# A change to a kernel

A Trainium2 kernel in Tile for eight cores. Each change is traced through the code before it is run; then its result is given, and at the end why.

## The inputs

From the reference program:

~~~python
kernel_name = 'mk_flamingo_gated_d2_seqx_r4_a143e5'
~~~

The reference program's inputs, by name, type and shape, before any split over the cores:

~~~text
x: bfloat16 [8, 256, 1024]
ctx_4096: bfloat16 [8, 256, 1024]
g_xattn: bfloat16 [2]
g_ffn: bfloat16 [2]
L0_xattn_to_q_w: bfloat16 [256, 256]
L0_xattn_to_q_b: bfloat16 [256]
L0_xattn_to_k_w: bfloat16 [256, 256]
L0_xattn_to_k_b: bfloat16 [256]
L0_xattn_proj_k: bfloat16 [1024, 128]
L0_xattn_merge_w: bfloat16 [256, 256]
L0_xattn_merge_b: bfloat16 [256]
L0_xattn_mlp_w1: bfloat16 [512, 512]
L0_xattn_mlp_b1: bfloat16 [512]
L0_xattn_bn_gamma: bfloat16 [512]
L0_xattn_bn_beta: bfloat16 [512]
L0_xattn_bn_mean: bfloat16 [512]
L0_xattn_bn_var: bfloat16 [512]
L0_xattn_mlp_w2: bfloat16 [256, 512]
L0_xattn_mlp_b2: bfloat16 [256]
L0_ffn_identity: bfloat16 [1024, 1024]
L1_ffn_w_gate: bfloat16 [512, 1024]
L1_ffn_s_wgate: bfloat16 [512]
L1_ffn_w_up: bfloat16 [512, 1024]
L1_ffn_s_wup: bfloat16 [512]
L1_ffn_w_down: bfloat16 [1024, 512]
L1_ffn_s_wdown: bfloat16 [1024]
L1_ffn_inv_gate: bfloat16 [1024]
L1_ffn_inv_up: bfloat16 [1024]
L1_ffn_inv_inter: bfloat16 [512]
~~~

## The kernel

This version passes the check below. Parts that the changes do not touch are left out, as marked.

~~~python
from contextlib import ExitStack
import concourse.tile as tile
from concourse import mybir
BF = mybir.dt.bfloat16
F16 = mybir.dt.float16
F32 = mybir.dt.float32
AF = mybir.ActivationFunctionType
ALU = mybir.AluOpType
AX = mybir.AxisListType
MAGIC = 12582912.0
def input_shard_spec():
    ax = ("core_a", "core_b", "hbm")
    return {"x": (ax, None, None), "ctx_4096": (ax, None, None)}
def kernel(tc, ins, outs):
    nc = tc.nc
    out = outs[0]
    V, S, G, T = nc.vector, nc.scalar, nc.gpsimd, nc.tensor
    with (
        tc.sbuf_pool(name="const", bufs=1) as cp,
        tc.psum_pool(name="ps", bufs=2) as pp,
        tc.sbuf_pool(name="resid", bufs=1) as xp,
        tc.sbuf_pool(name="small", bufs=2) as sp,
        ExitStack() as es,
    ):
        l0 = ExitStack()
        wp = l0.enter_context(tc.sbuf_pool(name="work", bufs=1))
        rp = l0.enter_context(tc.sbuf_pool(name="rot", bufs=2))
        def psA(name, dt=F32, shape=(128, 1024)):
# ... lines 29 to 48 stand in the diff
            for g in range(2):
                S.dma_start(out=vr1[2 * i + g:2 * i + g + 1, :].rearrange("o (h d) -> o h d", d=16), in_=src[g:g + 1])
        mrg = wp.tile([128, 2, 256], BF, name="mrg")
        nc.sync.dma_start(out=mrg[:], in_=ins["L0_xattn_merge_w"].rearrange("(t p) n -> p t n", p=128))
        w1T = wp.tile([128, 4, 512], BF, name="w1T")
        nc.sync.dma_start_transpose(out=w1T[:], in_=ins["L0_xattn_mlp_w1"][:, :])
        vr2 = wp.tile([32, 128], BF, name="vr2")
        G.memset(vr2[:], 0.0)
        r = 0
        vcol = {}
        for nm, n in (("bn_var", 4), ("mlp_b1", 4), ("bn_gamma", 4), ("bn_beta", 4), ("bn_mean", 4), ("mlp_b2", 2), ("merge_b", 2)):
            nc.sync.dma_start(out=vr2[r:r + n, :], in_=ins["L0_xattn_" + nm][:].rearrange("(t p) -> t p", p=128))
            vcol[nm] = r
            r += n
        ctx_bf = wp.tile([128, 2, 1024], BF, name="ctx_bf")
        nc.sync.dma_start(out=ctx_bf[:], in_=ins["ctx_4096"][0].rearrange("(t p) n -> p t n", p=128))
        w2T = wp.tile([128, 4, 256], BF, name="w2T")
        nc.sync.dma_start_transpose(out=w2T[:], in_=ins["L0_xattn_mlp_w2"][:, :])
        idT = cp.tile([128, 8, 1024], BF, name="idT")
        nc.sync.dma_start_transpose(out=idT[:], in_=ins["L0_ffn_identity"][:, :])
        def bc(nm, n):
            t = cp.tile([128, n], BF, name="bc_" + nm)
            nc.sync.dma_start(out=t[:], in_=ins["L1_ffn_" + nm][:].partition_broadcast(128))
            return t
        igB, iuB, iiB = bc("inv_gate", 1024), bc("inv_up", 1024), bc("inv_inter", 512)
        sgB, suB, sdB = bc("s_wgate", 512), bc("s_wup", 512), bc("s_wdown", 1024)
        wgT = cp.tile([128, 8, 512], BF, name="wgT")
        nc.sync.dma_start_transpose(out=wgT[:], in_=ins["L1_ffn_w_gate"][:, :])
        wuT = cp.tile([128, 8, 512], BF, name="wuT")
        nc.sync.dma_start_transpose(out=wuT[:], in_=ins["L1_ffn_w_up"][:, :])
        wdT = cp.tile([128, 4, 1024], BF, name="wdT")
        nc.sync.dma_start_transpose(out=wdT[:], in_=ins["L1_ffn_w_down"][:, :])
        nhalf = cp.tile([128, 4], F32, name="nhalf")
        G.memset(nhalf[:], -0.5)
        ones = cp.tile([128, 128], F32, name="ones")
        G.memset(ones[:], 1.0)
        onb = cp.tile([128, 128], BF, name="onb")
        G.memset(onb[:], 1.0)
        idf = cp.tile([128, 128], F32, name="idf")
        G.affine_select(out=idf[:], in_=ones[:], pattern=[[-1, 128]], compare_op=ALU.is_equal, fill=0.0, base=0, channel_multiplier=1)
        idb = cp.tile([128, 128], BF, name="idb")
        G.tensor_copy(idb[:], idf[:])
        pm0 = cp.tile([128, 2, 4], F32, name="pm0")
        G.affine_select(out=pm0[:], in_=ones[:, 0:8].rearrange("p (a b) -> p a b", a=2), pattern=[[-16, 2], [-32, 4]], compare_op=ALU.is_ge, fill=0.0, base=0, channel_multiplier=1)
        pm1 = cp.tile([128, 2, 4], F32, name="pm1")
        G.affine_select(out=pm1[:], in_=pm0[:], pattern=[[16, 2], [32, 4]], compare_op=ALU.is_ge, fill=0.0, base=15, channel_multiplier=-1)
        sj0 = cp.tile([128, 4, 4], F32, name="sj0")
# ... lines 96 to 101 stand in the diff
        S.activation(tg[:], gx[:], AF.Tanh)
        S.preload_act_table_set("natural_log_exp_and_others")
        def coefs(m, ve, tag):
            rs = sp.tile([128, 1], F32, name="rs", tag="rs" + tag)
            G.tensor_tensor(rs[:], ve, nhalf[:, 0:1], op=ALU.pow)
# ... lines 107 to 114 stand in the diff
                V.bn_stats(st[:, hf, :], x_bf[ct][:, hf * 512:hf * 512 + 512])
# ... lines 116 to 153 stand in the diff
        for ct in range(2):
            for j in range(8):
# ... lines 156 to 161 stand in the diff
        vbl = wp.tile([128, 2, 4, 2, 32], F16, name="vbl")
        G.memset(vbh[:], 0.0)
        G.memset(vbl[:], 0.0)
# ... lines 165 to 189 stand in the diff
        onB = wp.tile([128, 2, 32], F16, name="onB")
        G.memset(onB[:], 0.0)
        G.memset(onB[:, 0, 0:16], 1.0)
        G.memset(onB[:, 1, 16:32], 1.0)
        mpad = [wp.tile([128, 4, 32], BF, name=f"mpad{i}") for i in range(4)]
        for t in mpad:
            G.memset(t[:], 0.0)
        idh = cp.tile([128, 128], F16, name="idh")
        G.tensor_copy(idh[:], idf[:])
        bd32 = cp.tile([128, 128], F16, name="bd32")
        G.memset(bd32[:], 0.0)
        for i in range(4):
            G.memset(bd32[32 * i:32 * i + 32, 32 * i:32 * i + 32], 1.0)
        kvB = cp.tile([128, 2, 128], F16, name="kvB")
        G.memset(kvB[:], 0.0)
        mTs = wp.tile([128, 1024], BF, name="mTs")
        def rowmax(hf):
            for i in range(4):
                nt = 4 * hf + i
                mp = mpad[i]
                nsl = slice(nt * 128, nt * 128 + 128)
                for rr in range(2):
                    p = psA("s1")
                    for g in range(2):
                        for r2 in range(2):
                            r = 2 * rr + r2
                            T.matmul(p[:, r2 * 512 + g * 256:r2 * 512 + g * 256 + 256], qh[32 * r:32 * r + 32, g, nsl],
                                     kbh[32 * r:32 * r + 32, g].rearrange("p a k -> p (a k)"), start=True, stop=True)
                    V.tensor_reduce(mp[:, 2 * rr:2 * rr + 2, 0:4], p[:].rearrange("p (r j k) -> p r j k", r=2, j=4), axis=AX.X, op=ALU.max)
                    yield
            tp = psA("mtp", BF, (128, 4, 128))
            for i in range(4):
                T.transpose(tp[:, i, :], mpad[i][:].rearrange("p r j -> p (r j)"), idb[:])
            V.tensor_copy(mTs[:, hf * 512:hf * 512 + 512], tp[:].rearrange("p a b -> p (a b)"))
            yield
        wbh = wp.tile([128, 2, 512], F16, name="wbh")
        wbl = wp.tile([128, 2, 512], F16, name="wbl")
# ... lines 227 to 233 stand in the diff
            S.copy(vc[:], v2p[:])
            vcb = cp.tile([128, 32], BF, name="vcb")
            S.copy(vcb[:], v2p[:])
            def col(nm, i=0, n=1):
                return vc[:, vcol[nm] + i:vcol[nm] + i + n]
# ... lines 239 to 249 stand in the diff
            G.tensor_tensor(bs[:], t4[:], col("bn_gamma", 0, 4), op=ALU.mult)
# ... lines 251 to 257 stand in the diff
            G.tensor_tensor(bb[:], bb[:], bs[:], op=ALU.mult)
            G.tensor_tensor(bb[:], bb[:], col("bn_beta", 0, 4), op=ALU.add)
# ... lines 260 to 266 stand in the diff
                V.tensor_reduce(nm[:], ctx_bf[:, ct, :], axis=AX.X, op=ALU.max, negate=True)
# ... lines 268 to 278 stand in the diff
                kr = sp.tile([128, 1], F32, name="kr", tag="kr")
                V.reciprocal(kr[:], ks[:])
                G.tensor_tensor(kr[:], kr[:], tg[:, 1:2], op=ALU.mult)
# ... lines 282 to 321 stand in the diff
                    mf = rp.tile([128, 512], F32, name="mf", tag="mf")
# ... lines 323 to 336 stand in the diff
            hh = rp.tile([128, 4, 512], F16, name="hh", tag="hh")
# ... lines 338 to 362 stand in the diff
        def drive(*gens):
            gens = list(gens)
            while gens:
                for g in list(gens):
# ... lines 367 to 378 stand in the diff
        gp = es.enter_context(tc.sbuf_pool(name="gather", bufs=1, reuse_waits="tile"))
        def sums_coefs(st, tag):
            a = sp.tile([128, 2], F32, name="a", tag="sa" + tag)
            V.tensor_reduce(a[:], st[:], axis=AX.X, op=ALU.add)
            V.tensor_scalar_mul(a[:], a[:], 1.0 / 1024)
            nv = sp.tile([128, 1], F32, name="nv", tag="nv" + tag)
            V.scalar_tensor_tensor(nv[:], a[:, 0:1], a[:, 0:1], a[:, 1:2], ALU.mult, ALU.subtract)
            V.tensor_scalar(nv[:], nv[:], -1.0, 1e-5, ALU.mult, ALU.add)
            return coefs(a[:, 0:1], nv[:], tag)
        def stream(ct):
            sfx = str(ct)
            x2 = x1[ct]
            sls = [slice(0, 512), slice(512, 1024)]
            rs, nb = sums_coefs(s1[ct], "1")
            xn = rp.tile([128, 1024], F16, name="xn", tag="xn")
            S.activation(xn[:], x1[ct][:], AF.Identity, bias=nb[:], scale=rs[:])
            yield
            tp = psC("tp", (128, 1024), F16)
            for j in range(8):
                T.transpose(tp[:, j * 128:j * 128 + 128], xn[:, j * 128:j * 128 + 128], idh[:])
            xnT = rp.tile([128, 8, 128], F16, name="xnT", tag="xnT")
            S.copy(xnT[:].rearrange("p a b -> p (a b)"), tp[:])
            yield
            st2 = sp.tile([128, 2, 2], F32, name="st2", tag="st2")
            ip = psA("ip")
            for hf, sl in enumerate(sls):
                for j in range(8):
                    T.matmul(ip[:, sl], xnT[:, j, :], idT[:, j, sl], start=j == 0, stop=j == 7)
                V.scalar_tensor_tensor(x2[:, sl], ip[:, sl], tg[:, 2:3], x2[:, sl], ALU.mult, ALU.add, accum_out=st2[:, 0, hf:hf + 1])
                sq = rp.tile([128, 512], BF, name="sq", tag="sq")
                S.activation(sq[:], x2[:, sl], AF.Square, accum_out=st2[:, 1, hf:hf + 1])
            yield
            rs, nb = sums_coefs(st2, "2")
            yb = rp.tile([128, 1024], BF, name="yb", tag="yb")
            S.activation(yb[:], x2[:], AF.Identity, bias=nb[:], scale=rs[:])
            yield
            tp = psC("tpy", (128, 1024), BF)
            for j in range(8):
                T.transpose(tp[:, j * 128:j * 128 + 128], yb[:, j * 128:j * 128 + 128], idb[:])
            my = sp.tile([128, 32], BF, name="my", tag="my")
            V.tensor_reduce(my[:], tp[:].rearrange("p (g c) -> p g c", c=32), axis=AX.X, op=ALU.max)
            yield
            mr = rp.tile([128, 32, 32], BF, name="mr", tag="mr")
            G.tensor_copy(mr[:], my[:].unsqueeze(2).to_broadcast([128, 32, 32]))
            mrv = mr[:].rearrange("p (j g) c -> p j (g c)", j=8)
            mps = psA("mps")
            for j in range(8):
                T.matmul(mps[:, j * 128:j * 128 + 128], mrv[:, j, :], idb[:], start=True, stop=True)
            yield
            df = rp.tile([128, 1024], F32, name="df", tag="f32a")
            V.scalar_tensor_tensor(df[:], x2[:], rs[:], mps[:], ALU.mult, ALU.subtract)
            e = rp.tile([128, 1024], F16, name="e", tag="e")
            S.activation(e[:], df[:], AF.Exp, bias=nb[:])
            yield
            dp = psA("dp")
            for sl in sls:
                T.matmul(dp[:, sl], bd32[:], e[:, sl], start=True, stop=True)
            rc = rp.tile([128, 1024], F32, name="rc", tag="rc")
            S.activation(rc[:], dp[:], AF.Ln)
            S.activation(rc[:], rc[:], AF.Exp, scale=-1.0)
            yield
            op = psA("op")
            for sl in sls:
                T.matmul(op[:, sl], kvB[:, ct, :], e[:, sl], start=True, stop=True)
            x3 = x2
            st3 = sp.tile([128, 2, 2], F32, name="st3", tag="st3")
            V.tensor_tensor(rc[:], op[:], rc[:], op=ALU.mult)
            for hf, sl in enumerate(sls):
                V.scalar_tensor_tensor(x3[:, sl], rc[:, sl], 1.0, x2[:, sl], ALU.mult, ALU.add, accum_out=st3[:, 0, hf:hf + 1])
                sq = rp.tile([128, 512], BF, name="sq", tag="sq")
                S.activation(sq[:], x3[:, sl], AF.Square, accum_out=st3[:, 1, hf:hf + 1])
            yield
            rs, nb = sums_coefs(st3, "3")
            z = rp.tile([128, 1024], BF, name="z", tag="z")
            S.activation(z[:], x3[:], AF.Identity, bias=nb[:], scale=rs[:])
            yield
            def quant(src, inv, n, tag):
                xs = rp.tile([128, n], F32, name="xs", tag="xs")
                V.tensor_tensor(xs[:], src[:], inv[:], op=ALU.mult)
                am = sp.tile([128, 1], F32, name="am", tag="am" + tag)
                V.tensor_reduce(am[:], xs[:], axis=AX.X, op=ALU.max, apply_absolute_value=True)
                sc = sp.tile([128, 1], F32, name="sc", tag="sc" + tag)
                V.tensor_scalar(sc[:], am[:], 1.0 / 127.0, 1e-8, ALU.mult, ALU.max)
                ri = sp.tile([128, 1], F32, name="ri", tag="ri" + tag)
                V.reciprocal(ri[:], sc[:])
                V.tensor_scalar(xs[:], xs[:], ri[:], MAGIC, ALU.mult, ALU.add)
                qb = rp.tile([128, n], BF, name="qb", tag="qb")
                V.tensor_scalar_add(qb[:], xs[:], -MAGIC)
                return qb, sc
            def flip(qb, n, tag):
                tp = psC("tq", (128, n), BF)
                for j in range(n // 128):
                    T.transpose(tp[:, j * 128:j * 128 + 128], qb[:, j * 128:j * 128 + 128], idb[:])
                qT = rp.tile([128, n // 128, 128], BF, name="qT", tag="qT")
                S.copy(qT[:].rearrange("p a b -> p (a b)"), tp[:])
                return qT
            qg = quant(z, igB, 1024, "g")
            yield
            gT = flip(qg[0], 1024, "g")
            qu = quant(z, iuB, 1024, "u")
            yield
            uT = flip(qu[0], 1024, "u")
            res = []
            for qT, sc, w, sw, tag in ((gT, qg[1], wgT, sgB, "g"), (uT, qu[1], wuT, suB, "u")):
                p = psC("gp" + tag)
                for j in range(8):
                    T.matmul(p[:], qT[:, j, :], w[:, j, :], start=j == 0, stop=j == 7)
                o = rp.tile([128, 512], F32, name="o" + tag, tag="o" + tag)
                V.scalar_tensor_tensor(o[:], p[:], sc[:], sw[:], ALU.mult, ALU.mult)
                res.append(o)
                if tag == "g":
                    sg = rp.tile([128, 512], F32, name="sg", tag="sg")
                    V.tensor_scalar_max(sg[:], o[:], -43.0)
                    S.activation(sg[:], sg[:], AF.Exp, scale=-1.0)
                    S.activation(sg[:], sg[:], AF.Ln, bias=1.0)
                    S.activation(sg[:], sg[:], AF.Exp, scale=-1.0)
                    V.tensor_tensor(o[:], o[:], sg[:], op=ALU.mult)
                yield
            ga, up = res
            V.tensor_tensor(ga[:], ga[:], up[:], op=ALU.mult)
            ib = rp.tile([128, 512], BF, name="ib", tag="ib")
            V.tensor_scalar(ib[:], ga[:], 10.0, -10.0, ALU.min, ALU.max)
            qi, si = quant(ib, iiB, 512, "i")
            tsi = sp.tile([128, 1], F32, name="tsi", tag="tsi")
            V.tensor_tensor(tsi[:], si[:], tg[:, 3:4], op=ALU.mult)
            yield
            iT = flip(qi, 512, "i")
            fp = psA("fp")
            mine = gp.tile([128, 1024], BF, name="mine" + sfx)
            for sl in sls:
                for j in range(4):
                    T.matmul(fp[:, sl], iT[:, j, :], wdT[:, j, sl], start=j == 0, stop=j == 3)
                fo = rp.tile([128, 512], F32, name="fo", tag="fo")
                V.scalar_tensor_tensor(fo[:], fp[:, sl], tsi[:], sdB[:, sl], ALU.mult, ALU.mult)
                V.tensor_tensor(mine[:, sl], fo[:], x3[:, sl], op=ALU.add)
                yield
# ... lines 515 to 519 left out
            nc.sync.dma_start(out=out[:, ct * 128:ct * 128 + 128, :].rearrange("r p n -> p r n"), in_=every[:])
        ga, gb = stream(0), stream(1)
        for _ in range(2):
            next(ga)
        drive(ga, gb)
~~~

## The check

Each version is built for the chip and then run in the instruction-level simulator with its race detector on. The run must end, and the outputs must be finite and agree with the reference within bounds. A version can fail by a data race, a semaphore race, a deadlock, NaN or inf, wrong values, a read of memory that it has not written, or a refusal by the build. The simulator fills memory that was never written with NaN and refuses most reads of bytes that still belong to an earlier tile. Tile gives a tile its slot at its first write; tiles of one tag take their slots in the order in which the code first writes them, while other ready work may be reordered; a deadlock over slots is found when the kernel is built.

## Change 1, to the kernel above

~~~diff
--- before.py
+++ after.py
@@ -29,20 +29,20 @@
             return pp.tile(list(shape), dt, name=name, tag="A", bufs=3)
         def psC(name, shape=(128, 512), dt=F32):
             return pp.tile(list(shape), dt, name=name, tag="C", bufs=2)
+        proj = wp.tile([128, 8, 128], BF, name="proj")
+        S.dma_start(out=proj[:], in_=ins["L0_xattn_proj_k"].rearrange("(t p) n -> p t n", p=128))
+        x_bf = [wp.tile([128, 1024], BF, name=f"x_bf{i}") for i in range(2)]
+        ctxT = wp.tile([128, 8, 256], BF, name="ctxT")
+        wqT = wp.tile([128, 2, 256], BF, name="wqT")
+        wkT = wp.tile([128, 2, 256], BF, name="wkT")
+        nc.sync.dma_start(out=x_bf[0][:], in_=ins["x"][0, 0:128, :])
+        nc.sync.dma_start(out=x_bf[1][:], in_=ins["x"][0, 128:256, :])
+        nc.sync.dma_start_transpose(out=ctxT[:], in_=ins["ctx_4096"][0])
+        nc.sync.dma_start_transpose(out=wkT[:], in_=ins["L0_xattn_to_k_w"][:, :])
+        nc.sync.dma_start_transpose(out=wqT[:], in_=ins["L0_xattn_to_q_w"][:, :])
         gx = cp.tile([128, 4], BF, name="gx")
         S.dma_start(out=gx[:, 0:2], in_=ins["g_xattn"][:].partition_broadcast(128))
         S.dma_start(out=gx[:, 2:4], in_=ins["g_ffn"][:].partition_broadcast(128))
-        proj = wp.tile([128, 8, 128], BF, name="proj")
-        S.dma_start(out=proj[:], in_=ins["L0_xattn_proj_k"].rearrange("(t p) n -> p t n", p=128))
-        x_bf = [wp.tile([128, 1024], BF, name=f"x_bf{i}") for i in range(2)]
-        for ct in range(2):
-            nc.sync.dma_start(out=x_bf[ct][:], in_=ins["x"][0, ct * 128:ct * 128 + 128, :])
-        wqT = wp.tile([128, 2, 256], BF, name="wqT")
-        wkT = wp.tile([128, 2, 256], BF, name="wkT")
-        ctxT = wp.tile([128, 8, 256], BF, name="ctxT")
-        nc.sync.dma_start_transpose(out=wqT[:], in_=ins["L0_xattn_to_q_w"][:, :])
-        nc.sync.dma_start_transpose(out=ctxT[:], in_=ins["ctx_4096"][0])
-        nc.sync.dma_start_transpose(out=wkT[:], in_=ins["L0_xattn_to_k_w"][:, :])
         vr1 = wp.tile([4, 128], BF, name="vr1")
         for i, nm in enumerate(("to_q_b", "to_k_b")):
             src = ins["L0_xattn_" + nm][:].rearrange("(d g h) -> g h d", g=2, h=8)
@@ -96,6 +96,8 @@
         G.affine_select(out=sj0[:], in_=ones[:, 0:16].rearrange("p (a b) -> p a b", a=4), pattern=[[-1, 4], [-32, 4]], compare_op=ALU.is_equal, fill=0.0, base=0, channel_multiplier=1)
         par = cp.tile([128, 2], F32, name="par")
         V.tensor_reduce(par[:], pm1[:], axis=AX.X, op=ALU.add)
+        par4 = cp.tile([128, 2], F32, name="par4")
+        V.tensor_scalar_mul(par4[:], par[:], 0.25)
         sj = cp.tile([128, 4], F32, name="sj")
         V.tensor_reduce(sj[:], sj0[:], axis=AX.X, op=ALU.add)
         tg = cp.tile([128, 4], F32, name="tg")
@@ -107,8 +109,9 @@
             nb = sp.tile([128, 1], F32, name="nb", tag="nb" + tag)
             V.scalar_tensor_tensor(nb[:], m, -1.0, rs[:], ALU.mult, ALU.mult)
             return rs, nb
-        xh = [wp.tile([128, 1024], F16, name=f"xh{i}") for i in range(2)]
-        xl = [wp.tile([128, 1024], F16, name=f"xl{i}") for i in range(2)]
+        def perm(t, ct, g):
+            return t[:, ct, :].rearrange("p (d h) -> p h d", h=16)[:, 8 * g:8 * g + 8, :]
+        rsx, nbh, nbl = [], [], []
         for ct in range(2):
             st = sp.tile([128, 2, 6], F32, name="st", tag="st")
             for hf in range(2):
@@ -116,38 +119,25 @@
             mv = sp.tile([128, 2], F32, name="mv", tag="mv")
             V.bn_aggr(mv[:], st[:])
             ve = sp.tile([128, 1], F32, name="ve", tag="ve")
-            V.tensor_scalar_add(ve[:], mv[:, 1:2], 1e-5)
-            rs, nb = coefs(mv[:, 0:1], ve[:], "x")
-            V.tensor_scalar(xh[ct][:], x_bf[ct][:], rs[:], nb[:], ALU.mult, ALU.add)
-            xf = rp.tile([128, 1024], F32, name="xf", tag="f32a")
-            S.activation(xf[:], x_bf[ct][:], AF.Identity, bias=nb[:], scale=rs[:])
-            V.tensor_tensor(xl[ct][:], xf[:], xh[ct][:], op=ALU.subtract)
-        wqP = wp.tile([128, 2, 256], BF, name="wqP")
-        wkP = wp.tile([128, 2, 256], BF, name="wkP")
-        mgP = wp.tile([128, 2, 256], BF, name="mgP")
-        for dst, src, eng in ((wqP, wqT, S.copy), (wkP, wkT, G.tensor_copy), (mgP, mrg, G.tensor_copy)):
-            for ct in range(2):
-                eng(dst[:, ct, :].rearrange("p (h d) -> p h d", d=16), src[:, ct, :].rearrange("p (d h) -> p h d", h=16))
-        v1p = psC("v1p", (128, 4), BF)
-        T.transpose(v1p[:], vr1[:], idb[0:4, 0:4])
-        vc1 = cp.tile([128, 4], F32, name="vc1")
-        V.tensor_copy(vc1[:], v1p[:])
-        qh = wp.tile([128, 2, 1024], F16, name="qh")
-        ql = wp.tile([128, 2, 1024], F16, name="ql")
-        for hf in range(2):
-            sl = slice(hf * 512, hf * 512 + 512)
-            p = psA("qp", F32, (128, 2, 512))
-            for n, (m, ct) in enumerate(((xh, 0), (xh, 1), (xl, 0), (xl, 1))):
-                for g in range(2):
-                    T.matmul(p[:, g, :], wqP[:, ct, g * 128:g * 128 + 128], m[ct][:, sl], start=n == 0, stop=n == 3)
-            for g in range(2):
-                S.activation(qh[:, g, sl], p[:, g, :], AF.Identity, bias=vc1[:, g:g + 1])
-                V.scalar_tensor_tensor(ql[:, g, sl], p[:, g, :], vc1[:, g:g + 1], qh[:, g, sl], ALU.add, ALU.subtract)
-        csp = psC("csp", (128, 128))
-        for j in range(8):
-            T.matmul(csp[:], onb[:], proj[:, j, :], start=j == 0, stop=j == 7)
-        csB = wp.tile([128, 128], F32, name="csB")
-        S.copy(csB[:], csp[:])
+            G.tensor_scalar_add(ve[:], mv[:, 1:2], 1e-5)
+            rs = cp.tile([128, 1], F32, name=f"rsx{ct}")
+            G.tensor_tensor(rs[:], ve[:], nhalf[:, 0:1], op=ALU.pow)
+            nb = sp.tile([128, 1], F32, name="nb", tag="nbx")
+            V.scalar_tensor_tensor(nb[:], mv[:, 0:1], -1.0, rs[:], ALU.mult, ALU.mult)
+            nh = cp.tile([128, 1], F16, name=f"nbh{ct}")
+            V.tensor_copy(nh[:], nb[:])
+            nl = cp.tile([128, 1], F16, name=f"nbl{ct}")
+            V.tensor_tensor(nl[:], nb[:], nh[:], op=ALU.subtract)
+            rsx.append(rs)
+            nbh.append(nh)
+            nbl.append(nl)
+        wqh = wp.tile([128, 2, 256], F16, name="wqh")
+        wql = wp.tile([128, 2, 256], F16, name="wql")
+        for ct in range(2):
+            pv = wqT[:, ct, :].rearrange("p (d h) -> p h d", h=16)
+            hv = wqh[:, ct, :].rearrange("p (h d) -> p h d", d=16)
+            V.tensor_scalar_mul(hv, pv, rsx[ct][:])
+            V.scalar_tensor_tensor(wql[:, ct, :].rearrange("p (h d) -> p h d", d=16), pv, rsx[ct][:], hv, ALU.mult, ALU.subtract)
         cph = wp.tile([128, 2, 128], F16, name="cph")
         cpl = wp.tile([128, 2, 128], F16, name="cpl")
         pc = psA("cpp", F32, (128, 2, 128))
@@ -156,6 +146,35 @@
                 T.matmul(pc[:, ct, :], ctxT[:, j, ct * 128:ct * 128 + 128], proj[:, j, :], start=j == 0, stop=j == 7)
         S.copy(cph[:], pc[:])
         V.tensor_tensor(cpl[:], pc[:], cph[:], op=ALU.subtract)
+        csp = psC("csp", (128, 128))
+        for j in range(8):
+            T.matmul(csp[:], onb[:], proj[:, j, :], start=j == 0, stop=j == 7)
+        csB = wp.tile([128, 128], F32, name="csB")
+        S.copy(csB[:], csp[:])
+        qh = wp.tile([128, 2, 1024], F16, name="qh")
+        ql = wp.tile([128, 2, 1024], F16, name="ql")
+        vc1 = cp.tile([128, 4], F32, name="vc1")
+        def qmm(hf):
+            sl = slice(hf * 512, hf * 512 + 512)
+            p = psA("qp", F32, (128, 2, 512))
+            for g in range(2):
+                for n, (m, ct) in enumerate(((wqh, 0), (wqh, 1), (wql, 0), (wql, 1))):
+                    T.matmul(p[:, g, :], m[:, ct, g * 128:g * 128 + 128], x_bf[ct][:, sl], start=n == 0, stop=n == 3)
+            return p
+        def qout(hf, p, g):
+            sl = slice(hf * 512, hf * 512 + 512)
+            S.activation(qh[:, g, sl], p[:, g, :], AF.Identity, bias=vc1[:, g:g + 1])
+            V.scalar_tensor_tensor(ql[:, g, sl], p[:, g, :], vc1[:, g:g + 1], qh[:, g, sl], ALU.add, ALU.subtract)
+        qp0 = qmm(0)
+        v1p = psC("v1p", (128, 4))
+        for c in range(4):
+            T.matmul(v1p[:, c:c + 1], vr1[:], idb[0:4, c:c + 1], start=True, stop=c >= 2)
+            if c < 2:
+                for n, (m, ct) in enumerate(((nbh, 0), (nbh, 1), (nbl, 0), (nbl, 1))):
+                    T.matmul(v1p[:, c:c + 1], perm(wqT, ct, c), m[ct][:], start=False, stop=n == 3)
+        S.copy(vc1[:], v1p[:])
+        for g in range(2):
+            qout(0, qp0, g)
         kbh = wp.tile([128, 2, 2, 128], F16, name="kbh")
         kbl = wp.tile([128, 2, 2, 128], F16, name="kbl")
         vbh = wp.tile([128, 2, 4, 2, 32], F16, name="vbh")
@@ -165,25 +184,29 @@
         pk = psA("kpp", F32, (128, 2, 128))
         for g in range(2):
             for n, (ct, m) in enumerate(((0, cph), (1, cph), (0, cpl), (1, cpl))):
-                T.matmul(pk[:, g, :], wkP[:, ct, g * 128:g * 128 + 128], m[:, ct, :], start=n == 0, stop=n == 3)
+                T.matmul(pk[:, g, :], perm(wkT, ct, g), m[:, ct, :], start=n == 0, stop=n == 3)
         kf = [None, None]
+        kq = [None, None]
         for g in range(2):
             kf[g] = rp.tile([128, 128], F32, name="kf", tag="kf")
             V.scalar_tensor_tensor(kf[g][:], csB[:], vc1[:, 2 + g:3 + g], pk[:, g, :], ALU.mult, ALU.add)
-            kq = rp.tile([128, 2, 128], F32, name="kq", tag="kq")
             for a in range(2):
-                V.tensor_scalar(kq[:, a, :], kf[g][:], par[:, a:a + 1], 0.25, ALU.mult, ALU.mult)
-            S.copy(kbh[:, g], kq[:])
-            V.tensor_tensor(kbl[:, g], kq[:], kbh[:, g], op=ALU.subtract)
-        vp = psC("vp", (128, 2, 128))
-        for g in range(2):
-            T.transpose(vp[:, g, :], kf[g][:], idf[:])
-        vpv = vp[:].rearrange("k g (r a d) -> k g r a d", a=2, d=16)
-        for g in range(2):
-            for a in range(2):
-                dh = vbh[:, g, :, a, 16 * a:16 * a + 16]
-                S.copy(dh, vpv[:, g, :, a, :])
-                V.tensor_tensor(vbl[:, g, :, a, 16 * a:16 * a + 16], vpv[:, g, :, a, :], dh, op=ALU.subtract)
+                V.tensor_scalar(kbh[:, g, a, :], kf[g][:], par[:, a:a + 1], 0.25, ALU.mult, ALU.mult)
+        def ksplit():
+            for g in range(2):
+                for a in range(2):
+                    V.scalar_tensor_tensor(kbl[:, g, a, :], kf[g][:], par4[:, a:a + 1], kbh[:, g, a, :], ALU.mult, ALU.subtract)
+            yield
+            vp = psC("vp", (128, 2, 128))
+            for g in range(2):
+                T.transpose(vp[:, g, :], kf[g][:], idf[:])
+            vpv = vp[:].rearrange("k g (r a d) -> k g r a d", a=2, d=16)
+            for g in range(2):
+                for a in range(2):
+                    dh = vbh[:, g, :, a, 16 * a:16 * a + 16]
+                    S.copy(dh, vpv[:, g, :, a, :])
+                    V.tensor_tensor(vbl[:, g, :, a, 16 * a:16 * a + 16], vpv[:, g, :, a, :], dh, op=ALU.subtract)
+            yield
         sel = wp.tile([128, 4, 128], BF, name="sel")
         for j in range(4):
             G.tensor_scalar(sel[:, j, :], ones[:], sj[:, j:j + 1], -1.0, ALU.mult, ALU.mult)
@@ -227,7 +250,13 @@
         bs = cp.tile([128, 4], F32, name="bs")
         bb = cp.tile([128, 4], F32, name="bb")
         x1 = [xp.tile([128, 1024], F32, name=f"x1_{i}") for i in range(2)]
+        wah = wp.tile([128, 2, 512], F16, name="wah")
+        wal = wp.tile([128, 2, 512], F16, name="wal")
         def fold():
+            for ct in range(2):
+                V.tensor_scalar_mul(wah[:, ct, :], w1T[:, ct, :], rsx[ct][:])
+                V.scalar_tensor_tensor(wal[:, ct, :], w1T[:, ct, :], rsx[ct][:], wah[:, ct, :], ALU.mult, ALU.subtract)
+            yield
             v2p = psC("v2p", (128, 32), BF)
             T.transpose(v2p[:], vr2[:], idb[0:32, 0:32])
             vc = cp.tile([128, 32], F32, name="vc")
@@ -239,11 +268,12 @@
             for g in range(2):
                 p = psC("wbp")
                 for ot in range(2):
-                    T.matmul(p[:], mgP[:, ot, g * 128:g * 128 + 128], w1T[:, 2 + ot, :], start=ot == 0, stop=ot == 1)
+                    T.matmul(p[:], perm(mrg, ot, g), w1T[:, 2 + ot, :], start=ot == 0, stop=ot == 1)
                 wbf = rp.tile([128, 512], F32, name="wbf", tag="wbf")
                 S.copy(wbf[:], p[:])
                 S.copy(wbh[:, g, :], p[:])
                 G.tensor_tensor(wbl[:, g, :], wbf[:], wbh[:, g, :], op=ALU.subtract)
+                yield
             t4 = cp.tile([128, 4], F32, name="t4")
             G.tensor_scalar_add(t4[:], col("bn_var", 0, 4), 0.001)
             G.tensor_tensor(t4[:], t4[:], nhalf[:], op=ALU.pow)
@@ -251,7 +281,9 @@
             p = psC("mbp", (128, 4))
             for t in range(4):
                 for ot in range(2):
-                    T.matmul(p[:, t:t + 1], w1T[:, 2 + ot, t * 128:t * 128 + 128], vcb[:, vcol["merge_b"] + ot:vcol["merge_b"] + ot + 1], start=ot == 0, stop=ot == 1)
+                    T.matmul(p[:, t:t + 1], w1T[:, 2 + ot, t * 128:t * 128 + 128], vcb[:, vcol["merge_b"] + ot:vcol["merge_b"] + ot + 1], start=ot == 0, stop=False)
+                for n, (m, ct) in enumerate(((nbh, 0), (nbh, 1), (nbl, 0), (nbl, 1))):
+                    T.matmul(p[:, t:t + 1], w1T[:, ct, t * 128:t * 128 + 128], m[ct][:], start=False, stop=n == 3)
             S.copy(t4[:], p[:])
             G.tensor_tensor(bb[:], t4[:], col("mlp_b1", 0, 4), op=ALU.add)
             G.tensor_tensor(bb[:], bb[:], col("bn_mean", 0, 4), op=ALU.subtract)
@@ -260,7 +292,8 @@
             tb2 = cp.tile([128, 2], F32, name="tb2")
             G.tensor_scalar_mul(tb2[:], col("mlp_b2", 0, 2), tg[:, 0:1])
             for ct in range(2):
-                S.activation(x1[ct][:], x_bf[ct][:], AF.Identity, bias=tb2[:, ct:ct + 1])
+                G.tensor_scalar_add(x1[ct][:], x_bf[ct][:], tb2[:, ct:ct + 1])
+            yield
         def kside():
             for ct in range(2):
                 nm = sp.tile([128, 1], F32, name="nm", tag="nm")
@@ -268,11 +301,13 @@
                 ke = rp.tile([128, 1024], BF, name="ke", tag="ke")
                 ks = sp.tile([128, 1], F32, name="ks", tag="ks")
                 S.activation(ke[:], ctx_bf[:, ct, :], AF.Exp, bias=nm[:], accum_out=ks[:])
+                yield
                 ktp = psC("ktp", (128, 1024), BF)
                 for j in range(8):
                     T.transpose(ktp[:, j * 128:j * 128 + 128], ke[:, j * 128:j * 128 + 128], idb[:])
                 keT = rp.tile([128, 8, 128], BF, name="keT", tag="keT")
                 S.copy(keT[:].rearrange("p a b -> p (a b)"), ktp[:])
+                yield
                 kvp = psC("kvp", (128, 128))
                 for j in range(8):
                     T.matmul(kvp[:], keT[:, j, :], ctxT[:, j, ct * 128:ct * 128 + 128], start=j == 0, stop=j == 7)
@@ -282,40 +317,46 @@
                 for i in range(4):
                     b = slice(32 * i, 32 * i + 32)
                     S.activation(kvB[b, ct, b], kvp[b, b], AF.Copy, scale=kr[b, :])
+                yield
         mh = [[wp.tile([128, 512], F16, name=f"mh{h}{g}") for g in range(2)] for h in range(2)]
         ml = [[wp.tile([128, 512], F16, name=f"ml{h}{g}") for g in range(2)] for h in range(2)]
         def attn(hf):
             sl = slice(hf * 512, hf * 512 + 512)
             units = [(g, a, rr) for g in range(2) for a in range(2) for rr in range(2)]
-            acc = {}
-            pend = []
-            def score(u):
-                g, a, rr = u
-                p = psA("s2", F32, (128, 2, 512))
-                ops = ((kbh[:, g, a, :], qh[:, g, sl]), (kbl[:, g, a, :], qh[:, g, sl]), (kbh[:, g, a, :], ql[:, g, sl]), (sel[:, 2 * g + a, :], mTs[:, sl]))
-                for n, (w, m) in enumerate(ops):
-                    for r2 in range(2):
-                        q = slice(64 * rr + 32 * r2, 64 * rr + 32 * r2 + 32)
-                        T.matmul(p[:, r2, :], w[q], m[q], start=n == 0, stop=n == 3)
-                pe = rp.tile([128, 2, 512], F16, name="pe", tag="pe", bufs=4)
-                S.activation(pe[:], p[:], AF.Exp)
-                return pe
-            def av(u, pe):
-                g, a, rr = u
-                if a == 0 and rr == 0:
+            ps, pes, acc = {}, {}, {}
+            def op(i, n, r2):
+                g, a, rr = units[i]
+                if i not in ps:
+                    ps[i] = psA("s2", F32, (128, 2, 512))
+                w, m = ((kbh[:, g, a, :], qh[:, g, sl]), (kbl[:, g, a, :], qh[:, g, sl]), (kbh[:, g, a, :], ql[:, g, sl]), (sel[:, 2 * g + a, :], mTs[:, sl]))[n]
+                q = slice(64 * rr + 32 * r2, 64 * rr + 32 * r2 + 32)
+                T.matmul(ps[i][:, r2, :], w[q], m[q], start=n == 0, stop=n == 3)
+            def slot(t):
+                i, n = divmod(t, 2)
+                for r2 in range(2):
+                    if i > 0:
+                        op(i - 1, n + 2, r2)
+                    if i < 8:
+                        op(i, n, r2)
+                if n == 1 and i > 0:
+                    pes[i - 1] = rp.tile([128, 2, 512], F16, name="pe", tag="pe", bufs=6)
+                    S.activation(pes[i - 1][:], ps[i - 1][:], AF.Exp)
+            def av(Q):
+                g, a = divmod(Q, 2)
+                if a == 0:
                     acc[g] = (psC("num"), psC("den"))
                 num, den = acc[g]
                 for k in range(3):
-                    for r2 in range(2):
-                        r = 2 * rr + r2
+                    for r in range(4):
                         q = slice(32 * r, 32 * r + 32)
+                        pe = pes[2 * Q + r // 2][:, r % 2, :]
                         if k == 0:
-                            T.matmul(num[q, :], vbh[:, g, r, a, :], pe[:, r2, :], start=a == 0, stop=False, tile_position=(0, 32 * r))
+                            T.matmul(num[q, :], vbh[:, g, r, a, :], pe, start=a == 0, stop=False, tile_position=(0, 32 * r))
                         elif k == 1:
-                            T.matmul(num[q, :], vbl[:, g, r, a, :], pe[:, r2, :], start=False, stop=a == 1, tile_position=(0, 32 * r))
+                            T.matmul(num[q, :], vbl[:, g, r, a, :], pe, start=False, stop=a == 1, tile_position=(0, 32 * r))
                         else:
-                            T.matmul(den[q, :], onB[:, a, :], pe[:, r2, :], start=a == 0, stop=a == 1, tile_position=(0, 32 * r))
-                if a == 1 and rr == 1:
+                            T.matmul(den[q, :], onB[:, a, :], pe, start=a == 0, stop=a == 1, tile_position=(0, 32 * r))
+                if a == 1:
                     lnd = rp.tile([128, 512], F32, name="lnd", tag="lnd")
                     S.activation(lnd[:], den[:], AF.Ln)
                     S.activation(lnd[:], lnd[:], AF.Exp, scale=-1.0)
@@ -323,14 +364,16 @@
                     V.tensor_tensor(mf[:], num[:], lnd[:], op=ALU.mult)
                     V.tensor_copy(mh[hf][g][:], mf[:])
                     V.tensor_tensor(ml[hf][g][:], mf[:], mh[hf][g][:], op=ALU.subtract)
-            for u in units:
-                pend.append((u, score(u)))
-                if len(pend) > 2:
-                    av(*pend.pop(0))
-                yield
-            while pend:
-                av(*pend.pop(0))
-                yield
+            for t in range(18):
+                slot(t)
+                if t % 4 == 1 and t >= 9:
+                    av(t // 4 - 2)
+                if t % 2 == 1:
+                    yield
+            av(2)
+            yield
+            av(3)
+            yield
         s1 = [cp.tile([128, 2, 2], F32, name=f"s1_{i}") for i in range(2)]
         def mlp(hf):
             sl = slice(hf * 512, hf * 512 + 512)
@@ -338,25 +381,28 @@
             hl = rp.tile([128, 4, 512], F16, name="hl", tag="hl")
             for t in range(4):
                 hs = slice(t * 128, t * 128 + 128)
-                p = psC("hp")
-                seq = [(w1T[:, ct, hs], m[ct][:, sl]) for m in (xh, xl) for ct in range(2)]
+                if t % 2 == 0:
+                    p2 = psA("hp", F32, (128, 2, 512))
+                p = p2[:, t % 2, :]
+                seq = [(m[:, ct, hs], x_bf[ct][:, sl]) for m in (wah, wal) for ct in range(2)]
                 for g in range(2):
                     seq += [(wbh[:, g, hs], mh[hf][g][:]), (wbl[:, g, hs], mh[hf][g][:]), (wbh[:, g, hs], ml[hf][g][:])]
                 for n, (a, b) in enumerate(seq):
-                    T.matmul(p[:], a, b, start=n == 0, stop=n == len(seq) - 1)
+                    T.matmul(p, a, b, start=n == 0, stop=n == len(seq) - 1)
                 hfp = rp.tile([128, 512], F32, name="hfp", tag="hfp")
-                S.activation(hfp[:], p[:], AF.Relu, bias=bb[:, t:t + 1], scale=bs[:, t:t + 1])
+                S.activation(hfp[:], p, AF.Relu, bias=bb[:, t:t + 1], scale=bs[:, t:t + 1])
                 G.tensor_copy(hh[:, t, :], hfp[:])
                 V.tensor_tensor(hl[:, t, :], hfp[:], hh[:, t, :], op=ALU.subtract)
                 yield
+            p2 = psA("op", F32, (128, 2, 512))
             for ct in range(2):
-                p = psC("op")
+                p = p2[:, ct, :]
                 n = 0
                 for m in (hh, hl):
                     for t in range(4):
-                        T.matmul(p[:], w2T[:, t, ct * 128:ct * 128 + 128], m[:, t, :], start=n == 0, stop=n == 7)
+                        T.matmul(p, w2T[:, t, ct * 128:ct * 128 + 128], m[:, t, :], start=n == 0, stop=n == 7)
                         n += 1
-                V.scalar_tensor_tensor(x1[ct][:, sl], p[:], tg[:, 0:1], x1[ct][:, sl], ALU.mult, ALU.add, accum_out=s1[ct][:, 0, hf:hf + 1])
+                V.scalar_tensor_tensor(x1[ct][:, sl], p, tg[:, 0:1], x1[ct][:, sl], ALU.mult, ALU.add, accum_out=s1[ct][:, 0, hf:hf + 1])
                 sq = rp.tile([128, 512], BF, name="sq", tag="sq")
                 S.activation(sq[:], x1[ct][:, sl], AF.Square, accum_out=s1[ct][:, 1, hf:hf + 1])
                 yield
@@ -367,12 +413,22 @@
                     try:
                         next(g)
                     except StopIteration:
-                        gens.remove(g)
-        drive(rowmax(0))
-        fold()
+                        gens[:] = [o for o in gens if o is not g]
+        def chain(*gens):
+            for g in gens:
+                yield from g
+        def q1():
+            p = qmm(1)
+            yield
+            for g in range(2):
+                qout(1, p, g)
+                yield
+        drive(rowmax(0), chain(ksplit(), q1(), fold(), kside()))
         drive(rowmax(1), attn(0))
-        kside()
-        drive(attn(1), mlp(0))
+        a1, m0 = attn(1), mlp(0)
+        for _ in range(2):
+            next(a1)
+        drive(a1, a1, m0)
         drive(mlp(1))
         l0.close()
         rp = es.enter_context(tc.sbuf_pool(name="strm", bufs=2, reuse_waits="tile"))
~~~

### Trace

1. The hunks in order.
 - DMA order: `proj`, `x_bf`, `ctxT`, `wkT`, `wqT` load ahead of `gx`; same tiles.
 - `par4`: [128,2] F32 in `cp`.
 - `xh`/`xl` go; `perm`, `rsx`, `nbh`, `nbl` arrive.
 - `wqP`/`wkP`/`mgP` go; `wqh`/`wql` (F16) fold the scale into the query weights.
 - `qmm`/`qout` split the q projection; `v1p` becomes a matmul sum with the norm shift.
 - `kbh` is written directly; `kbl` and the v split move to `ksplit`.
 - `fold` and `kside` become generators; `wah`/`wal`, a shift inside `mbp`, `x1` on GpSimd.
 - `attn` is re-pipelined with `slot(t)`, `pe` bufs 6, `av(Q)`.
 - `mlp` takes tag A pairs `p2`.
 - `drive` removes by identity; `chain`, `q1`, `drive(a1, a1, m0)`.

2. Query algebra. The old product was W^T(rs·x+nb)+b. The new weights are `wqh`≈W·rs with `wql` the remainder (`ALU.mult, ALU.subtract` gives pv·rs−hv), times the bf16 `x_bf`. The missing W^T·nb enters `v1p` columns 0 and 1 through `nbh`+`nbl`; columns 2 and 3 carry only the k biases. `perm` yields h from 8g to 8g+7, then d, which is the column order of the removed `wqP[:, ct, g*128:...]`. Values agree.

3. Operands of `v1p`. `vr1[:]` is K=4, M=128, against `idb[0:4, c:c+1]`, giving `vr1[c,:]` on 128 partitions. The next four matmuls have K=128, M=8·16, N=1. BF against F16 is the pairing that `wqP` with `xh` had. Is a stationary operand with two free dims (steps 1 and 16) legal? The partition comes from dim 0 and later dims step inside the row, which the Trainium skill's SBUF page allows. Whether the builder wants a flat view is not printed; this is a residual risk.

4. Written bits in `v1p`. Each `start=True` clears the bits of the whole bank on the written quadrants, by the Trainium skill's PSUM page. Column 0 runs start, then four adds, ending with stop at n=3, before column 1 starts. A cleared bit on column 0 then matters to nobody, since data stays. Columns 2 and 3 are single matmuls. All four columns are written before `S.copy(vc1[:], v1p[:])`. `mbp` has the same shape: ot=0 start, ot=1, then four adds, per t. Closed.

5. Who writes what `qout` and the k path read? `vc1` is copied before `qout(0, qp0, g)` and before `kf`. `csB` is copied ahead of `qmm`. `par4` comes from `par`. `vbh` and `vbl` are memset before `ksplit` fills them. `kbl = kf·par4 − kbh`, and 0.25 is a power of two, so it is the remainder of `kbh`. Both `kf` tiles fit the two slots and no third is requested. Closed.

6. First drive. `rowmax(0)` has 8 yields and one more; it needs `qh` columns 0 to 511, written by `qout(0,…)`, and `kbh`. The chain gives `ksplit` 2, `q1` 3, `fold` 4, `kside` 6. `qp` of `q1` is held over two trips: order in tag A is qp, s1, s1, and the next s1 comes after the second `qout`. With 3 slots that is exactly enough, even in strict rotation. Tag C users (`vp`, `v2p`, `wbp`, `mbp`, `ktp`, `kvp`) are written and read within a trip. `qh` columns 512 on exist before `rowmax(1)`, which is driven later.

7. `fold`: `x1` on GpSimd reads SBUF only, so PSUM is not touched. `wah`/`wal` scale `w1T[:, 0:2]`, the chunks formerly paired with `xh`. The shift W1^T·nb joins `mbp` before `bs` scales `bb`. `perm(mrg, ot, g)` replaces `mgP`. Consistent.

8. `slot(t)`, unit i. t=0: op(0,0). t=1: op(0,1). t=2: op(0,2), op(1,0). t=3: op(0,3), op(1,1), then exp of unit 0. t=16, 17: op(7,2), op(7,3), exp of unit 7. Each unit gets n=0..3 once in order, start at 0 and stop at 3. Bank r2 of one tile always sees row group 64rr+32·r2, so two row tiles never share a bank.

9. `av` calls. t=9 gives 9//4−2=0, t=13 gives 1, t=17 gives 17//4−2=2. After the loop `av(2)` is called again, then `av(3)`. Does the repeat double a sum? Q=2 is g=1, a=0, so `acc[g] = (psC("num"), psC("den"))` makes fresh tiles and the matmuls use `start=a == 0`. The first pair is written and then dropped; the second pair starts anew and `av(3)` completes it. No double count.

10. Can the dropped pair block? Tag C has 2 slots. num and den of the first call have only TensorE writers, all issued before the second call; a release depends on all accessors, so it can fire. The bank is then overwritten by TensorE, whose matmuls complete in program order per the Trainium skill, and `start=True` clears each quadrant at r. The dropped group never got stop, but the PSUM page states that `last_mm` has no observable effect. The work is wasted, not harmful.

11. `pe` slots. `av(0)` at t=9 reads pes 0,1 (made at t=3,5); `av(1)` pes 2,3; `av(2)` pes 4,5 (t=11,13); `av(3)` pes 6,7 (t=15,17). pes 6 reuses pes 0's slot and pes 7 pes 1's, both read at t=9. In `attn(1)` the first new tile takes pes 2's slot, read at t=13. No cycle.

12. Tag A with `drive(rowmax(1), attn(0))`: at a yield one s2 is open; s1 and the next s2 make three. Even in strict rotation the following s1 would need only the first s2, whose exp is already written. Fine.

13. Tag A with `drive(a1, a1, m0)`. Two pre-trips leave s2_1 open. Round 1: s2_2, s2_3, hp(t=0). Round 2: s2_4, s2_5, then t=1 finishes that hp. Round 3: s2_6 may take its slot, finished already; s2_7; the next hp. Round 4: t=16,17 need no new tile. Never more than three live: hp, an open s2 and the new one. The last `op` pair comes after both hp tiles are read. Closes.

14. `drive`: when `a1` ends, both entries leave `gens`; the stale second entry of the copied list raises StopIteration again and is caught. `m0` runs on. `mlp(0)` reads `mh[0]` from the finished `attn(0)`; `mlp(1)` follows all of `attn(1)`.

15. Space. `xh`, `xl`, `wqP`, `wkP`, `mgP`, `xf` and `kq` go; `wqh`, `wql`, `wah`, `wal` and two `pe` slots (2 KiB each) come. Net shrinkage. Names `rsx0`, `nbh0` and so on are distinct in `cp`.

16. Weighing. No printed line gives a fault. The riskiest new access is the second `av(2)` over tag C, closed by the fresh `psC` tiles and `start=a == 0`; next is the two-free-dim stationary view from `perm`, which no rule refuses. The forecast is that the version passes, with a small chance of a builder refusal.

Verdict before the run: it passes the check (chance of passing: 77 in 100).

### Result

The version was refused by the build.

~~~text
AssertionError: matmul: the stationary operand (lhsT) lowers to [[512, 128], [1, 8], [16, 16]], which must be a [K, M] pattern with exactly one free dimension (got 3 dims including the partition dim); slice or rearrange lhsT so its free dims merge (the compiler back end: "RHS AP can only have one free dimension")
~~~

## Trying a fix

Step 3 raised this view as a residual risk and step 16 waved it through. The message reads the stationary operand as 128 partitions at row step 512 (2 x 256 elements), then [1, 8] for h and [16, 16] for d. These two free dims cannot merge, since 8 steps of 1 do not reach 16. They come from `perm`, which the change passes straight to `T.matmul`. The `v1p` product with `perm(wqT, ct, c)` is issued first; `perm(wkT, ct, g)` in `pk` and `perm(mrg, ot, g)` in `wbp` lower to the same pattern. A repair has to supply the same columns in one free dimension. Swapping the operands would put the result in another layout, so the copies `wqP`, `wkP` and `mgP` return, while the scale folding stays.

~~~diff
--- before.py
+++ after.py
@@ -110,6 +110,10 @@
             V.scalar_tensor_tensor(nb[:], m, -1.0, rs[:], ALU.mult, ALU.mult)
             return rs, nb
-        def perm(t, ct, g):
-            return t[:, ct, :].rearrange("p (d h) -> p h d", h=16)[:, 8 * g:8 * g + 8, :]
+        wqP = wp.tile([128, 2, 256], BF, name="wqP")
+        wkP = wp.tile([128, 2, 256], BF, name="wkP")
+        mgP = wp.tile([128, 2, 256], BF, name="mgP")
+        for dst, src, eng in ((wqP, wqT, S.copy), (wkP, wkT, G.tensor_copy), (mgP, mrg, G.tensor_copy)):
+            for ct in range(2):
+                eng(dst[:, ct, :].rearrange("p (h d) -> p h d", d=16), src[:, ct, :].rearrange("p (d h) -> p h d", h=16))
         rsx, nbh, nbl = [], [], []
         for ct in range(2):
@@ -172,5 +176,5 @@
             if c < 2:
                 for n, (m, ct) in enumerate(((nbh, 0), (nbh, 1), (nbl, 0), (nbl, 1))):
-                    T.matmul(v1p[:, c:c + 1], perm(wqT, ct, c), m[ct][:], start=False, stop=n == 3)
+                    T.matmul(v1p[:, c:c + 1], wqP[:, ct, c * 128:c * 128 + 128], m[ct][:], start=False, stop=n == 3)
         S.copy(vc1[:], v1p[:])
         for g in range(2):
@@ -185,5 +189,5 @@
         for g in range(2):
             for n, (ct, m) in enumerate(((0, cph), (1, cph), (0, cpl), (1, cpl))):
-                T.matmul(pk[:, g, :], perm(wkT, ct, g), m[:, ct, :], start=n == 0, stop=n == 3)
+                T.matmul(pk[:, g, :], wkP[:, ct, g * 128:g * 128 + 128], m[:, ct, :], start=n == 0, stop=n == 3)
         kf = [None, None]
         kq = [None, None]
@@ -269,5 +273,5 @@
                 p = psC("wbp")
                 for ot in range(2):
-                    T.matmul(p[:], perm(mrg, ot, g), w1T[:, 2 + ot, :], start=ot == 0, stop=ot == 1)
+                    T.matmul(p[:], mgP[:, ot, g * 128:g * 128 + 128], w1T[:, 2 + ot, :], start=ot == 0, stop=ot == 1)
                 wbf = rp.tile([128, 512], F32, name="wbf", tag="wbf")
                 S.copy(wbf[:], p[:])
~~~

Every former `perm` operand becomes a 128-column slice with one free dim of step 1, holding the same h-then-d order. The copies add 3 KiB per partition, less than `xh`, `xl` and `xf` gave back. The first build stopped early, so later faults may have been hidden: the repeated `av(2)` with its unclosed group, and slot order in tags A and C. The slot counts close on paper, which leaves a moderate risk. Chance of passing: 80 in 100.

The patched version stopped with an error in the simulator.

~~~text
concourse.bass_interp.WorkerFailure: Worker process crashed during simulation: 1 (exit code 1), 2 (exit code 1), 3 (exit code 1), 4 (exit code 1), 5 (exit code 1), 6 (exit code 1), 7 (exit code 1), 8 (exit code 1)
Worker 1 raised RuntimeError: I-769: start=True matmul into num_767 clears the has_written bits of its PSUM bank on partitions 0-31 while an accumulation group is still open there (no stop=True yet): that group's next start=False matmul would overwrite its partial sums instead of accumulating
(The other workers' errors are in this exception's `raised`, and on stderr.)
~~~

### A second try, on top of the first

The build now finishes, so the first fault is gone and a second one that it hid shows. The message names `start=True` into `num_767` on partitions 0-31 while a group is open in that bank. In `attn`, `t % 4 == 1 and t >= 9` holds at t=9, 13 and 17, so the loop calls `av(0)`, `av(1)` and `av(2)`; the changed tail calls `av(2)` again. Q=2 has a=0, so its products open `num` and `den` without a stop, which only `av(3)` gives. The second call takes fresh tiles in the two tag C slots and restarts over the first pair. Step 10 took that for harmless. Each Q has to run once; the tail call goes, since the loop's call already keeps the spacing of four slots.

~~~diff
--- before.py
+++ after.py
@@ -375,6 +375,4 @@
                 if t % 2 == 1:
                     yield
-            av(2)
-            yield
             av(3)
             yield
~~~

Q now runs 0, 1, 2, 3 once each, so each `num` and `den` opens at a=0 and closes at a=1 before its bank is reused. `av(2)` at t=17 reads units 4 and 5, whose exps were written at t=11 and 13. `attn` gives 10 yields instead of 11, which leaves the tag A order alone. The `v1p`, `mbp` and `hp` groups close in turn. Remaining risk is numerical or a race not yet reached. Chance of passing: 85 in 100.

The patched version passed the check.

The run confirms both patches together; the patched version was not run on a chip. They cure the build refusal and end the repeated group. The three copies undo that part of the change. The first cause's "8 steps of 1 do not reach 16" is the wrong test: h is the outer dim, and merging needs its step to be 16·16 = 256, not 1. Dropping the second `av(2)` removes one yield and no needed value.

## Why change 1 failed

Two rules decide the case, each given by a message. Outside DoubleRow, a stationary operand must lower to one free dimension: its free dims have to merge. Before the change the packed copies `wqP`, `wkP` and `mgP` kept these lines inside that rule.

The second is the simulator's, as its message puts it for matmuls like these: no `start=True` into a bank and quadrant where a group is still open, even if nothing will add to that group again. Before the change `units` gave each (g, a, rr) one call of `av`, so each group closed before its bank was reused.

On a chip. The build refuses this version, so no program exists and nothing reaches a chip.

The trace in hindsight. Step 3 went wrong. It asked about the right operand, "Is a stationary operand with two free dims (steps 1 and 16) legal?", and answered from the SBUF page's rule that later dims step along the partition. That rule settles which bytes an access pattern reaches, not how many free dims a stationary operand may take. Step 16 then played the "residual risk" down to "a small chance of a builder refusal", with "which no rule refuses": absence of a rule taken as permission.

The printed code gave a warning. The removed block copied each weight into `wqP`, `wkP` and `mgP` for no purpose but the permutation. Step 7's "Consistent" for `perm(mrg, ot, g)` holds for values only.

Steps 9 and 10 saw the repeated `av(2)`, and rightly found that it changes no value: the first pair is never added to or read again. But step 10's "wasted, not harmful" judged the slots and the values, while the check also objects to a group restarted over before its stop. It argued from the chip ignoring `last_mm`; the simulator goes by the open group. A call with no use was reason enough to count the calls as a slip.

Step 16 repeated both errors: its "No printed line gives a fault" is false, and it counted the second `av(2)` as "closed by the fresh `psC` tiles and `start=a == 0`", which settles the values but not the open group.

Step 14 is wrong in a detail of the failing version: there `attn(1)` yields 9 + 2 = 11 times, so after the two early calls its end falls on the second `a1` entry of round 5, and no stale entry is left. In the patched version, with 10 yields, the end falls on the first entry and the stale one does raise StopIteration again. Either way `m0` runs on.

To carry over. When a rearranged or strided view becomes a matmul's stationary operand, write out its [step, count] list and check that the free dims merge into one. When a loop over accumulation groups gets a tail, list the calls and check that each group is stopped before the next `start=True` into its bank on its quadrants.
